# A change to a kernel

A Trainium2 kernel in raw Bass. Each change is traced through the code before it is run; then its result is given, and at the end why.

## The inputs

From the reference program:

~~~python
kernel_name = 'mk_adaln_d2_jaxref_r8_752c05'
~~~

The reference program's inputs, by name, type and shape:

~~~text
L0_attn_x: float32 [8, 512, 128]
L0_attn_in_proj_w: float32 [772, 128]
L0_attn_conv_w: float32 [512, 4]
L0_attn_conv_b: float32 [512]
L0_attn_dt_bias: float32 [4]
L0_attn_A_log: float32 [4]
L0_attn_D: float32 [4]
L0_attn_norm_w: float32 [256]
L0_attn_out_proj_w: float32 [128, 256]
L0_ffn_gate_w: float32 [8, 128]
L0_ffn_W1: float32 [8, 128, 128]
L0_ffn_b1: float32 [8, 128]
L0_ffn_W2: float32 [8, 128, 128]
L0_ffn_b2: float32 [8, 128]
L0_c: float32 [8, 128]
L0_wmod: float32 [128, 768]
L1_attn_Wq: float32 [128, 128]
L1_attn_bq: float32 [128]
L1_attn_Wk: float32 [128, 128]
L1_attn_bk: float32 [128]
L1_attn_Wv: float32 [128, 128]
L1_attn_bv: float32 [128]
L1_attn_Wo: float32 [128, 128]
L1_attn_bo: float32 [128]
L1_ffn_Wr: float32 [8, 128]
L1_ffn_br: float32 [8]
L1_ffn_W1: float32 [8, 512, 128]
L1_ffn_b1: float32 [8, 512]
L1_ffn_W2: float32 [8, 128, 512]
L1_ffn_b2: float32 [8, 128]
L1_ffn_gamma: float32 [128]
L1_ffn_beta: float32 [128]
L1_c: float32 [8, 128]
L1_wmod: float32 [128, 768]
~~~

## The kernel

This version passes the check below. Parts that the changes do not touch are left out, as marked.

~~~python
from contextlib import ExitStack
import concourse.bass as bass
from concourse import mybir
P = 128
F32 = mybir.dt.float32
F32R = mybir.dt.float32r
I32 = mybir.dt.int32
U32 = mybir.dt.uint32
ALU = mybir.AluOpType
ACT = mybir.ActivationFunctionType
AX = mybir.AxisListType
NB = 8
SEQ = 512
NC = SEQ // P
NT = NB * NC
D = 128
DI = 256
NH = 4
HD = DI // NH
NTAP = 4
NE = 8
FF = 512
NG = FF // P
EPS = 1e-5
CAP = int(1.25 * NB * SEQ / NE)
NTOK = NB * SEQ
REGION = NTOK + P
TILES = 2 * NTOK // P + NE
ROW = D + 4
class Chip:
    def __init__(self, nc, a, ctx):
        self.nc, self.a, self.ctx = nc, a, ctx
        self.bank = [ctx.enter_context(nc.psum_tensor(f"bank{i}", [P, 512], F32)) for i in range(8)]
        self.S = {}
        self.base = {}
        self.retired = []
        sb = lambda name, shape, dt=F32: ctx.enter_context(nc.sbuf_tensor(name, shape, dt))
        self.x = sb("x", [P, NT, D])
        self.h_all = sb("h_all", [P, NB, SEQ])
        self.ident = sb("ident", [P, P])
        self.ones = sb("ones", [P, P])
        self.half_neg = sb("half_neg", [P, NC])
        self.eps = sb("eps", [P, NC])
# ... lines 44 to 46 left out
        self.gate_rows = sb("gate_rows", [P, 3, NB, D])
        self.lg = sb("lg", [P, NT, NE])
# ... lines 49 to 55 stand in the diff
        self.attn_b = sb("attn_b", [P, 2])
        self.bv = sb("bv", [P, D])
        self.bo = sb("bo", [P, D])
        self.wr = sb("wr", [P, NE])
# ... lines 60 to 73 stand in the diff
        for n in counting_on:
            old, stands_at = self.retired.pop(0) if self.retired else (None, 0)
            self.S[n] = self.S[old] if old else self.ctx.enter_context(self.nc.semaphore(n))
            self.base[n] = stands_at
    def wait(self, e, name, n):
        if not isinstance(n, int) or n > 0:
            e.wait_ge(self.S[name], n + self.base[name] if name in self.base else n)
    def alone(self, e, s):
        if not isinstance(s, int):
            e.nop(nofuse=True)
def bc3(ap, n, m):
    return ap.rearrange("p (h o) -> p h o", o=1).broadcast_to([P, n, m])
def conditioning(nc, k, a, ctx, spare):
    x, ident, ones, mod, rows0, gate_rows = k.x, k.ident, k.ones, k.mod, k.rows0, k.gate_rows
    bank, S = k.bank, k.S
    k.sems(("c_in", "x_in", "aw_in", "c_tanh", "c_dve", "c_mm", "c_mod", "c_gate", "c_row_mm", "c_ev_a", "c_ev_d", "c_set"))
    sb = lambda name, shape, dt=F32: ctx.enter_context(nc.sbuf_tensor(name, shape, dt))
# ... lines 91 to 98 left out
    def start_sp(sp):
        for dst, key in ((cT[:], "cT"), (wmod, "wmod"), (pick, "pick"), (ident[:], "ident")):
            sp.dma_start(dst, a[key]).then_inc(S["c_in"], 16)
        sp.dma_start(x[:], a["x"].rearrange("b (c p) d -> p (b c) d", p=P)).then_inc(S["x_in"], 16)
        for dst, key in ((k.attn_w, "attn_w"), (k.attn_b, "attn_b"), (k.bv, "bv"), (k.bo, "bo"), (k.wr, "wr"), (k.br, "br"), (k.iota, "iota")):
# ... lines 104 to 109 left out
    def start_act(act):
        ac = nc.scalar
# ... lines 112 to 117 left out
        for b in range(NB):
            act.wait_ge(S["c_row_mm"], 2 * b + 2)
            src = bank[2 + 2 * (b % 3)]
# ... lines 121 to 126 left out
        def step(ins):
            n[0] += 1
            ins.then_inc(S["c_dve"], 1)
            dve.wait_ge(S["c_dve"], n[0])
# ... lines 131 to 133 left out
        step(v.scalar_tensor_tensor(out=cu[:], in0=cu[:], scalar=1.0, in1=cT[:], op0=ALU.add, op1=ALU.mult))
# ... lines 135 to 140 left out
        step(v.scalar_tensor_tensor(out=gates, in0=sign, scalar=1.0, in1=size, op0=ALU.subtract, op1=ALU.mult))
# ... lines 142 to 153 left out
        t_ = nc.tensor
# ... lines 155 to 174 left out
def mixer(nc, chip, a):
    x, h_all, ident, mod, ones, lg, ix, rows0, bank, S = (
        chip.x, chip.h_all, chip.ident, chip.mod, chip.ones, chip.lg, chip.ix, chip.rows0, chip.bank, chip.S)
    half_neg, eps, wait, alone = chip.half_neg[:, 0:1], chip.eps[:, 0:1], chip.wait, chip.alone
    with ExitStack() as ctx:
        def sb(name, shape, dt=F32):
            return ctx.enter_context(nc.sbuf_tensor(name, shape, dt))
# ... lines 182 to 226 left out
        yz = sb("yz", [P, 2, DI]); ysq = sb("ysq", [P, DI]); ss = sb("ss", [P, 2, 1]); sse = sb("sse", [P, 2, 1]); rr = sb("rr", [P, 2, 1])
        yt = sb("yt", [P, 2, DI])
# ... lines 229 to 235 stand in the diff
            "d_abs", "d_exp", "d_ln", "d_dt", "d_dta", "d_da", "d_tr", "d_tz", "d_scan", "d_tr2", "d_cum", "d_mm", "d_tot",
            "s_xc", "s_tr", "s_g", "s_bc", "s_xb", "s_lt", "s_mt", "s_xdt", "s_xdw", "s_xd",
# ... lines 238 to 242 left out
        FIRST, LAST = -9, NT + 3
        def slots(e, body):
# ... lines 245 to 256 left out
        def bc3(ap, n, m):
            return ap.rearrange("p (h o) -> p h o", o=1).broadcast_to([P, n, m])
        @block.sync
        def _(sp):
            start_sp(sp)
            for dst, key in ((wstage[:, 0, :], "w_xbc"), (cwb, "conv_w"), (wz[:], "w_zdt"), (conv_b[:], "conv_b"), (dt_b[:], "dt_b"),
                             (a_log[:], "a_log"), (d_bc[:], "d_bc"), (norm_w[:], "norm_w"), (wo[:], "w_out"),
                             (gw[:], "gate_w"), (ident4[:], "ident4"), (sel[:], "sel"), (sel127[:], "sel127")):
# ... lines 265 to 270 stand in the diff
            g = nc.gpsimd
            n = [0]
            def step(ins):
                n[0] += 1
                ins.then_inc(S["set_pool"], 1)
                pool.wait_ge(S["set_pool"], n[0])
# ... lines 277 to 280 left out
            pool.wait_ge(S["w_in"], 16 * 13)
# ... lines 282 to 294 left out
            def body(s, b, c, has):
# ... lines 296 to 442 left out
            def step(ins):
                n[0] += 1
                ins.then_inc(S["set_dve"], 1)
                dve.wait_ge(S["set_dve"], n[0])
# ... lines 447 to 698 left out
    chip.retired = [(n, NT) for n in (
        "ln1_stats", "ln1_mv", "ln1_ve", "ln1_rs", "ln1_xn", "res_1", "res_2", "h_staged", "f_mm", "f_t", "z_mm", "z_act", "z_dt", "z_s",
        "s_xc", "s_tr", "s_g", "s_bc", "s_xb", "s_lt", "s_mt", "s_xdt", "s_xdw", "s_xd", "s_ymm", "s_smm", "s_sd", "s_y3", "s_yz",
        "s_ss", "s_sse", "s_rr", "t_y", "t_h2", "o_mm", "o_x", "ln2_stats", "ln2_mv", "ln2_ve", "ln2_rs", "ln2_xn",
        "r_mm", "r_lg", "r_mx", "r_mi")]
def l0_experts(nc, k, a):
    x, h_all, ones, lg, ix, bank, S = k.x, k.h_all, k.ones, k.lg, k.ix, k.bank, k.S
    wait, alone = k.wait, k.alone
    k.sems(("g_step", "g_cnt", "g_flag", "g_in", "g_sh", "g_exp", "g_comb", "g_hmm", "g_hev", "g_ymm", "g_acc", "g_gated", "g_x"))
    with ExitStack() as ctx:
        sb = lambda name, shape, dt=F32: ctx.enter_context(nc.sbuf_tensor(name, shape, dt))
# ... lines 710 to 712 left out
        w1 = sb("g_w1", [P, NE, D]); w2 = sb("g_w2", [P, NE, D]); b1 = sb("g_b1", [P, NE]); b2 = sb("g_b2", [1, NE, D])
        ht = sb("g_ht", [P, 2, SEQ]); acc = sb("g_acc_sb", [P, 2, NC, D]); gated = sb("g_gated_sb", [P, NC, D])
# ... lines 715 to 722 left out
            def step(ins):
                n[0] += 1
                ins.then_inc(S["g_step"], 1)
                dve.wait_ge(S["g_step"], n[0])
# ... lines 727 to 801 left out
        def _(pe):
# ... lines 803 to 805 left out
            with pe.If(any_expert_kept(pe)):
                pe.wait_ge(S["g_in"], 64)
                def hidden(b, e):
                    wait(pe, "g_hev", b * NE + e)
                    t_.matmul(bank[e % 2][:], w1[:, e, :], h_all[:, b, :], start=True, stop=True).then_inc(S["g_hmm"], 1)
                def sequence(b):
                    hidden(b, 0)
                    for e in range(NE):
                        wait(pe, "g_hev", b * NE + e + 1)
                        wait(pe, "g_acc", (b * NE + e) * NC)
                        for c in range(NC):
                            y = bank[4 + e % 2][:, c * P:c * P + P]
                            t_.matmul(y, ht[:, e % 2, c * P:c * P + P], w2[:, e, :], start=True, stop=False)
                            mm = t_.matmul(y, ones[0:1, :], b2[:, e, :], start=False, stop=True)
# ... lines 820 to 825 left out
def attention(nc, k, a):
    x, h_all, ident, mod, lg, bank, S = k.x, k.h_all, k.ident, k.mod, k.lg, k.bank, k.S
    wait, alone = k.wait, k.alone
# ... lines 829 to 833 left out
    with ExitStack() as ctx:
        sb = lambda name, shape, dt=F32: ctx.enter_context(nc.sbuf_tensor(name, shape, dt))
# ... lines 836 to 847 left out
        ediff = sb("ediff", [P, NC]); mk = sb("mk", [P, 2, NC, NE]); ms = sb("ms", [P, NC, NE]); rk = sb("rk", [P, NC, NE]); base = sb("base", [P, NC + 1, NE])
        mr = sb("mr", [P, 2, NC, NE]); posf = sb("posf", [P, 2, NC]); pos = sb("pos", [P, 2, NC], I32); wa = sb("wa", [P, NC])
        row = sb("row", [P, NC, 2, ROW]); scaled = sb("scaled", [P, NC, D])
        dest = sb("dest", [P, NT, 2], I32); tri = sb("tri", [P, P])
        h4_rows = h_all[:].rearrange("p b (c d) -> p (b c) d", c=NC)
        wq, wk, wv, wo = (k.attn_w[:, i, :] for i in range(4))
        block = ctx.enter_context(nc.Block())
        def run(e, body):
# ... lines 856 to 858 left out
            body(2, True, True, True, True)
            with e.Fori(3, NB - 1) as s:
                body(s, True, True, True, True)
            body(NB - 1, False, True, True, True)
            body(NB, False, False, True, True)
            body(NB + 1, False, False, False, True)
        def rows(s):
            return bass.ds(s * NC, NC)
        @block.sync
        def _(sp):
# ... lines 869 to 880 stand in the diff
            g.memset(row[:], 0.0)
            g.tensor_scalar(bq[:], k.attn_b[:, 0:1], 0.125, None, ALU.mult).then_inc(S["a_set"], 1)
            pool.wait_ge(S["a_set"], 1)
            def body(s, A, B, C, Q):
                if A:
                    wait(pool, "a_mv", NC * (s + 2))
                    g.tensor_tensor(ve_a[:], mv_a[:].rearrange("p c t -> p (c t)")[:, 1::2], k.eps[:], ALU.add).then_inc(S["a_ve"], 1)
                    wait(pool, "a_ve", s + 2)
                    g.tensor_tensor(rs_a[:], ve_a[:], k.half_neg[:], ALU.pow).then_inc(S["a_rs"], 1)
                if B:
                    wait(pool, "bo_x", s)
                    alone(pool, s)
                    g.tensor_tensor(bog[:], k.bo[:], k.gate_rows[:, 1, s, :], ALU.mult).then_inc(S["bog"], 1)
                    wait(pool, "bog", s + 1)
                    wait(pool, "a_xn", NC * (s + 1))
                    alone(pool, s)
                    g.tensor_tensor(x[:, rows(s), :], x[:, rows(s), :], bog[:].rearrange("p (o d) -> p o d", o=1).broadcast_to([P, NC, D]),
                                    ALU.add).then_inc(S["bo_x"], 1)
                    wait(pool, "op_mm", s)
                    alone(pool, s)
                    g.tensor_tensor(wog[:], wo, k.gate_rows[:, 1, s, :], ALU.mult).then_inc(S["wo_g"], 1)
                if C:
                    wait(pool, "b_mv", NC * s)
                    g.tensor_tensor(ve_b[:], mv_b[:].rearrange("p c t -> p (c t)")[:, 1::2], k.eps[:], ALU.add).then_inc(S["b_ve"], 1)
                    wait(pool, "b_ve", s)
# ... lines 906 to 912 stand in the diff
                        for i in range(2):
                            pool.indirect_dma_start(k.queue, bass.IndirectOffsetOnAxis(ap=pos[:, i, c:c + 1], axis=0),
                                                    row[:, c, i, :], None).then_inc(S["q_queued"], 16)
                if C:
                    wait(pool, "b_xn", NC * s)
                    alone(pool, s)
                    g.tensor_tensor(scaled[:], xn_b[:], k.moe_rows[:, s - 1, 1, :].rearrange("p (o d) -> p o d", o=1).broadcast_to([P, NC, D]),
                                    ALU.mult).then_inc(S["b_scaled"], 1)
                    wait(pool, "b_scaled", s)
                    wait(pool, "q_queued", 16 * 2 * NC * (s - 1))
                    alone(pool, s)
                    g.tensor_tensor(row[:, :, 0, 0:D], scaled[:], k.moe_rows[:, s - 1, 0, :].rearrange("p (o d) -> p o d", o=1).broadcast_to([P, NC, D]),
                                    ALU.add).then_inc(S["b_row"], 1)
            run(pool, body)
        @block.scalar
        def _(act):
            ac = nc.scalar
            act.wait_ge(S["a_set"], 1)
            def body(s, A, B, C, Q):
                if Q:
                    wait(act, "q_diff", s - 1)
                    ac.activation(ediff[:], ediff[:], ACT.Exp).then_inc(S["q_exp"], 1)
                if C:
                    wait(act, "ot_mm", s)
                    ac.activation(oT[:], bank[0][:], ACT.Copy).then_inc(S["ot_ev"], 1)
                if B:
                    wait(act, "q_mm", s + 1)
                    ac.activation(qT[:], bank[1][:], ACT.Identity, scale=0.125, bias=bq[:]).then_inc(S["q_ev"], 1)
                    wait(act, "k_mm", s + 1)
                    ac.activation(kT[:], bank[2][:], ACT.Identity, bias=k.attn_b[:, 1:2]).then_inc(S["k_ev"], 1)
                if Q:
                    wait(act, "b_row", s - 1)
                    alone(act, s)
                    ac.activation(row[:, :, 1, 0:D], row[:, :, 0, 0:D], ACT.Copy)
                    ac.activation(h4_rows[:, rows(s - 2), :], row[:, :, 0, 0:D], ACT.Copy).then_inc(S["b_rows"], 1)
                for c in range(NC):
                    if B:
                        wait(act, "sc_max", NC * s + c + 1)
                        ac.activation(pr[:, c, :], bank[5 + c % 2][:], ACT.Exp, bias=nmx[:, c:c + 1], accum_out=sm[:, c:c + 1]).then_inc(S["sc_exp"], 1)
                    if A and c == 1:
                        wait(act, "a_t", s + 2)
                        alone(act, s)
                        ac.activation(h3[:], bank[0][:], ACT.Identity, scale=mod[:, 1, 1, bass.ds(s + 1, 1)],
                                      bias=mod[:, 1, 0, bass.ds(s + 1, 1)]).then_inc(S["a_h"], 1)
                if C:
                    wait(act, "b_t", s)
                    alone(act, s)
                    ac.activation(h4[:], bank[1][:], ACT.Identity, scale=mod[:, 1, 4, bass.ds(s - 1, 1)],
                                  bias=mod[:, 1, 3, bass.ds(s - 1, 1)]).then_inc(S["b_h"], 1)
            run(act, body)
        @block.vector
        def _(dve):
# ... lines 965 to 968 left out
            def body(s, A, B, C, Q):
# ... lines 970 to 981 left out
                if C:
# ... lines 983 to 995 left out
                    for c in range(NC):
                        v.bn_aggr(mv_b[:, c, :], st_b[:, c, :]).then_inc(S["b_mv"], 1)
                for c in range(NC):
# ... lines 999 to 1002 left out
                    if A and c == 1:
                        wait(dve, "a_rs", s + 2)
                        wait(dve, "a_t", s + 1)
                        for c2 in range(NC):
                            v.tensor_scalar(xn_a[:, c2, :], x[:, (s + 1) * NC + c2, :], mv_a[:, c2, 0:1], rs_a[:, c2:c2 + 1],
                                            ALU.subtract, ALU.mult).then_inc(S["a_xn"], 1)
                    if C and c == 1:
                        wait(dve, "b_rs", s)
                        wait(dve, "b_t", s - 1)
                        for c2 in range(NC):
                            v.tensor_scalar(xn_b[:, c2, :], x[:, (s - 1) * NC + c2, :], mv_b[:, c2, 0:1], rs_b[:, c2:c2 + 1],
                                            ALU.subtract, ALU.mult).then_inc(S["b_xn"], 1)
                if B:
# ... lines 1016 to 1018 left out
                    wait(dve, "op_x", NC * s)
# ... lines 1020 to 1026 stand in the diff
                        wait(dve, "q_step", n[0])
                    wait(dve, "q_rank", s - 1)
# ... lines 1029 to 1032 left out
                    step(v.tensor_tensor(mr[:].rearrange("p i c e -> p i (c e)"), mk[:].rearrange("p i c e -> p i (c e)"),
                                         rk[:].rearrange("p (o c) e -> p o (c e)", o=1).broadcast_to([P, 2, NC * NE]), ALU.mult))
                    step(v.tensor_reduce(posf[:], mr[:], AX.X, ALU.add))
                    wait(dve, "q_queued", 16 * 2 * NC * (s - 2))
                    v.tensor_copy(pos[:], posf[:]).then_inc(S["q_pos"], 1)
                    v.tensor_copy(row[:, :, :, D:D + 1].bitcast(I32), dest[:, rows(s - 2), :].rearrange("p c (i o) -> p c i o", o=1)).then_inc(S["q_dest"], 1)
# ... lines 1039 to 1047 stand in the diff
                    v.tensor_tensor(lg4[:], bank[2][:, 0:NC * NE].rearrange("p (c e) -> p c e", c=NC),
                                    k.br[:].rearrange("p (o e) -> p o e", o=1).broadcast_to([P, NC, NE]), ALU.add).then_inc(S["b_lg"], 1)
# ... lines 1050 to 1057 left out
                    v.tensor_tensor(ediff[:].rearrange("p (c o) -> p c o", o=1), top[:, :, 1:2], top[:, :, 0:1], ALU.subtract).then_inc(S["q_diff"], 1)
# ... lines 1059 to 1062 left out
                    for i in range(2):
                        v.tensor_tensor(mk[:, i], topf[:, :, i:i + 1].broadcast_to([P, NC, NE]),
                                        k.iota[:].rearrange("p (o e) -> p o e", o=1).broadcast_to([P, NC, NE]), ALU.is_equal).then_inc(S["q_mask"], 1)
# ... lines 1066 to 1068 left out
            v.tensor_copy(k.filled[:], base[:, 0, :]).then_inc(S["q_filled"], 1)
            dve.wait_ge(S["q_filled"], 1)
        @block.tensor
        def _(pe):
            t_ = nc.tensor
            pe.wait_ge(S["l_in"], 48)
            def body(s, A, B, C, Q):
                if C:
                    wait(pe, "p_ev", NC * s)
                    wait(pe, "a_h", s + 1 if A or B else NB)
                    for i in range(NC):
                        mm = t_.matmul(bank[0][:], vv[:, i, :], pt[:, i, :], start=(i == 0), stop=(i == NC - 1))
                    mm.then_inc(S["ot_mm"], 1)
                if B:
                    wait(pe, "a_h", s + 1)
# ... lines 1084 to 1090 stand in the diff
                        mm = t_.matmul(bank[3][:, c * P:c * P + P], h3[:, c * P:c * P + P], wv, start=True, stop=True)
                    mm.then_inc(S["v_mm"], 1)
                if C:
# ... lines 1094 to 1096 left out
                    for c in range(NC):
                        mm = t_.matmul(bank[4][:, c * P:c * P + P], oT[:, c * P:c * P + P], wog[:], start=True, stop=True)
                    mm.then_inc(S["op_mm"], 1)
# ... lines 1100 to 1105 left out
                if A:
# ... lines 1107 to 1109 left out
                    for c in range(NC):
                        mm = t_.transpose(bank[0][:, c * P:c * P + P], xn_a[:, c, :], ident[:])
                    mm.then_inc(S["a_t"], 1)
# ... lines 1113 to 1118 left out
                if B:
                    for c in range(NC):
# ... lines 1121 to 1124 left out
                        for i in range(NC):
                            mm = t_.transpose(bank[7 if c % 2 == 0 else 3][:, i * P:i * P + P], pr[:, c, i * P:i * P + P], ident[:])
                        mm.then_inc(S["p_t"], 1)
                if C:
                    wait(pe, "b_xn", NC * s)
                    wait(pe, "q_ev", s + 1 if B else NB)
                    for c in range(NC):
                        mm = t_.transpose(bank[1][:, c * P:c * P + P], xn_b[:, c, :], ident[:])
                    mm.then_inc(S["b_t"], 1)
# ... lines 1134 to 1274 stand in the diff
            n = [0]
            def step(ins):
                n[0] += 1
# ... lines 1278 to 1285 stand in the diff
            step(v.tensor_reduce(tiles[:], over[:], AX.X, ALU.add))
            step(v.tensor_tensor_scan(ends[:], k.ones[:, 0:NE], tiles[:], 0.0, ALU.mult, ALU.add))
            step(v.tensor_scalar(skip[:], tiles[:], -float(P), float(REGION), ALU.mult, ALU.add))
            step(v.tensor_scalar(ends[:], ends[:], float(P), None, ALU.mult))
            step(v.tensor_tensor(past[:], bc3(tile_rows[:], TILES, NE), row(ends[:], TILES), ALU.is_ge))
            step(v.tensor_reduce(tile_f[:], past[:], AX.X, ALU.add))
            step(v.tensor_scalar(tile_f[:], tile_f[:], float(NE - 1), None, ALU.min))
            step(v.tensor_copy(tile_e[:], tile_f[:]))
            step(v.tensor_tensor(past[:], past[:], row(skip[:], TILES), ALU.mult))
            step(v.tensor_reduce(tile_r[:], past[:], AX.X, ALU.add))
# ... lines 1296 to 1383 stand in the diff
        mixer(nc, k, a)
# ... lines 1385 to 1389 left out
def _layouts(i):
# ... lines 1391 to 1406 left out
    return {
# ... lines 1408 to 1420 left out
        "ident": eye, "ident4": f(np.tile(eye, (1, NC))), "sel": f(sel.reshape(16, 16 * P)), "sel127": sel127,
# ... lines 1422 to 1435 left out
        "tile_rows": rep(np.arange(TILES, dtype=np.float32) * P),
# ... lines 1437 to 1453 left out
~~~

## The check

Each version is built for the chip and then run in the instruction-level simulator with its race detector on. The run must end, and the outputs must be finite and agree with the reference within bounds. A version can fail by a data race, a semaphore race, a deadlock, NaN or inf, wrong values, a read of memory that it has not written, or a refusal by the build. The simulator fills memory that was never written with NaN and refuses most reads of bytes that still belong to an earlier tile. The race detector takes semaphore waits and drains, with what follows from them, as order. Queue order serves between TensorE's matmuls and transposes, except in the row-tile case below; on another engine it does not order a compute instruction's write after an earlier compute instruction's read, whatever the distance. It also counts as data races, when nothing orders them, two engines on one PSUM bank and 32-partition quadrant, reads included; two matmuls from different row tiles of one tiling mode into one bank and quadrant; and two Pool instructions in which different Q7 cores both read or both write the same 16 partitions, the cores being counted from each operand's start partition. A wait on an engine's compute instruction covers its earlier compute instructions. Most reads of SBUF or PSUM bytes last written under another tensor's name are refused, padding included.

## Change 1, to the kernel above

~~~diff
--- before.py
+++ after.py
@@ -49,7 +49,6 @@
         self.ix = sb("ix", [P, NT, 2])
         self.iota = sb("iota", [P, NE])
         self.filled = sb("filled", [P, NE])
-        self.top_w = sb("top_w", [P, 2, NT])
         self.queue = nc.dram_tensor("queue", (NE * REGION + NE * P, ROW), F32).ap()
         self.results = nc.dram_tensor("results", (2 * NTOK + 2 * NE * P, D), F32).ap()
         self.attn_w = sb("attn_w", [P, 4, D])
@@ -60,14 +59,12 @@
         self.br = sb("br", [P, NE])
     def expert_weights(self, ctx):
         sb = lambda name, shape: ctx.enter_context(self.nc.sbuf_tensor(name, shape, F32))
-        self.w1 = sb("w1", [P, NE, FF])
+        self.w1 = sb("w1", [P, NE, FF + NG])
         self.w2 = sb("w2", [P, NE, NG, D])
-        self.b1 = sb("b1", [P, NE, FF])
         self.b2 = sb("b2", [P, NE, D])
         self.gamma, self.beta = sb("gamma", [P, D]), sb("beta", [P, D])
         self.gg, self.gb = sb("gg", [P, NB, D]), sb("gb", [P, NB, D])
-        self.starts, self.tile_rows, self.pad_at = sb("starts", [P, NE]), sb("tile_rows", [P, TILES]), sb("pad_at", [P, 1])
-        self.pad_rows = sb("pad_rows", [P, 2 * NE, ROW])
+        self.starts, self.tile_rows = sb("starts", [P, NE]), sb("tile_rows", [P, TILES])
     def sems(self, names, counting_on=()):
         for n in names:
             self.S[n] = self.ctx.enter_context(self.nc.semaphore(n))
@@ -229,7 +226,7 @@
         hc = sb("hc", [P, 2, P])
         lgc = sb("lgc", [P, 2, NE]); mx = sb("mx", [P, 2, NE]); mi = sb("mi", [P, 2, NE], U32)
         chip.sems((
-            "w_in", "set_pool", "set_dve", "set_act",
+            "w_in", "pad_in", "set_pool", "set_dve", "set_act",
             "pe_slot", "act_slot", "dve_slot", "pool_slot",
             "ln1_stats", "ln1_mv", "ln1_ve", "ln1_rs", "ln1_xn", "res_1", "res_2", "h_staged", "h_split", "h_split_hi",
             "f_mm", "f_v", "f_t", "z_mm", "z_act", "z_dt", "z_s",
@@ -265,6 +262,11 @@
                 sp.dma_start(dst, a[key]).then_inc(S["w_in"], 16)
             sp.wait_ge(S["w_in"], 16 * 13)
             sp.wait_ge(S["aw_in"], 16 * 7)
+            for e in range(NE):
+                sp.dma_start(chip.queue[e * REGION:(e + 1) * REGION, :].rearrange("(r p) w -> p r w", p=P),
+                             a["pad_rows"][:, e, :].rearrange("p (o w) -> p o w", o=1).broadcast_to([P, REGION // P, ROW])).then_inc(S["pad_in"], 16)
+            sp.dma_start(chip.queue[NE * REGION:, :].rearrange("(e p) r -> p e r", p=P), a["pad_rows"][:, NE:, :]).then_inc(S["pad_in"], 16)
+            sp.wait_ge(S["pad_in"], 16 * (NE + 1))
         @block.gpsimd
         def _(pool):
             start_pool(pool)
@@ -869,12 +871,12 @@
             for dst, key in ((dest[:], "dest"), (tri[:], "tri"), (k.filled[:], "queue_starts")):
                 sp.dma_start(dst, a[key]).then_inc(S["l_in"], 16)
             sp.wait_ge(S["l_in"], 48)
-            for dst, key in ((k.gamma, "gamma"), (k.beta, "beta"), (k.pad_rows, "pad_rows"), (k.starts, "queue_starts"), (k.tile_rows, "tile_rows"), (k.pad_at, "pad_at"),
-                             (k.w1, "w1"), (k.b1, "b1"), (k.w2, "w2"), (k.b2, "b2")):
-                sp.dma_start(dst[:], a[key]).then_inc(S["l_in"], 16)
-            sp.wait_ge(S["l_in"], 16 * 13)
-            sp.dma_start(k.queue[NE * REGION:, :].rearrange("(e p) r -> p e r", p=P), k.pad_rows[:, NE:, :]).then_inc(S["l_in"], 16)
-            sp.wait_ge(S["l_in"], 16 * 14)
+            for dst, src in ((k.gamma[:], a["gamma"]), (k.beta[:], a["beta"]), (k.starts[:], a["queue_starts"]), (k.tile_rows[:], a["tile_rows"]),
+                             (k.w1[:, :, 0:FF], a["w1"]), (k.w2[:], a["w2"]), (k.b2[:], a["b2"])):
+                sp.dma_start(dst, src).then_inc(S["l_in"], 16)
+            for e in range(NE):
+                sp.dma_start(k.w1[:, e, FF:], a["b1"][0, e].rearrange("(g p) -> p g", p=P), allow_slow_non_contiguous=True).then_inc(S["l_in"], 16)
+            sp.wait_ge(S["l_in"], 16 * 18)
         @block.gpsimd
         def _(pool):
             g = nc.gpsimd
@@ -906,7 +908,7 @@
                     g.tensor_tensor(rs_b[:], ve_b[:], k.half_neg[:], ALU.pow).then_inc(S["b_rs"], 1)
                 if Q:
                     wait(pool, "q_pos", s - 1)
-                    wait(pool, "q_dest", s - 1)
+                    wait(pool, "q_dest", 2 * (s - 1))
                     wait(pool, "b_rows", s - 1)
                     alone(pool, s)
                     for c in range(NC):
@@ -1020,7 +1022,7 @@
                     alone(dve, s)
                     v.reciprocal(rinv[:], sm[:]).then_inc(S["p_rinv"], 1)
                 if Q:
-                    n = [9 * (s - 2)]
+                    n = [8 * (s - 2)]
                     def step(ins):
                         n[0] = n[0] + 1
                         ins.then_inc(S["q_step"], 1)
@@ -1039,9 +1041,10 @@
                     wait(dve, "q_exp", s - 1)
                     v.tensor_scalar(wa[:], ediff[:], 1.0, None, ALU.add).then_inc(S["q_best"], 1)
                     wait(dve, "q_best", 2 * (s - 2) + 1)
-                    v.reciprocal(k.top_w[:, 0, rows(s - 2)], wa[:]).then_inc(S["q_best"], 1)
+                    v.reciprocal(row[:, :, 0, D + 1], wa[:]).then_inc(S["q_best"], 1)
                     wait(dve, "q_best", 2 * (s - 2) + 2)
-                    step(v.tensor_tensor(k.top_w[:, 1, rows(s - 2)], k.top_w[:, 0, rows(s - 2)], ediff[:], ALU.mult))
+                    v.tensor_tensor(row[:, :, 1, D + 1], row[:, :, 0, D + 1], ediff[:], ALU.mult).then_inc(S["q_dest"], 1)
+                    wait(dve, "q_dest", 2 * (s - 1))
                 if C:
                     wait(dve, "b_lg_mm", s)
                     alone(dve, s)
@@ -1084,7 +1087,7 @@
                     wait(pe, "b_h", s - 1)
                     t_.matmul(bank[1][:], wq, h3[:], start=True, stop=True).then_inc(S["q_mm"], 1)
                     wait(pe, "b_lg", s - 1)
-                    wait(pe, "q_step", 9 * (s - 2))
+                    wait(pe, "q_step", 8 * (s - 2))
                     t_.matmul(bank[2][:], wk, h3[:], start=True, stop=True).then_inc(S["k_mm"], 1)
                     wait(pe, "p_ev", NC * s)
                     for c in range(NC):
@@ -1134,141 +1137,116 @@
                     wait(pe, "b_h", s)
                     wait(pe, "k_ev", s + 1 if B else NB)
                     if Q:
-                        wait(pe, "q_step", 9 * (s - 2) + 6)
+                        wait(pe, "q_step", 8 * (s - 2) + 6)
                     for c in range(NC):
                         mm = t_.matmul(bank[2][:, c * NE:c * NE + NE], h4[:, c * P:c * P + P], k.wr[:], start=True, stop=True)
                     mm.then_inc(S["b_lg_mm"], 1)
             run(pe, body)
 def l1_experts(nc, k, a, out):
-    x, ident, bank, S, filled, w1, w2, b1, b2 = k.x, k.ident, k.bank, k.S, k.filled, k.w1, k.w2, k.b1, k.b2
-    wait, alone = k.wait, k.alone
+    x, ident, bank, S, filled, w1, w2, b2 = k.x, k.ident, k.bank, k.S, k.filled, k.w1, k.w2, k.b2
+    wait = k.wait
     UN = 8
-    k.sems(("e_step", "e_tab", "e_pad", "e_pads", "e_out")
-           + tuple(f"tile_in{i}" for i in range(UN)) + tuple(f"y_out{i}" for i in range(UN)) + ("y_in0", "y_in1"),
-           counting_on=("x_t", "x_ev", "h_mm", "h_ev", "ht_mm", "ht_ev", "y_mm", "y_ev",
-            "s_1", "s_2", "f_stats", "f_mv", "f_ve", "f_rs", "f_n", "f_x", "f_gg", "f_g", "f_x2"))
+    USED = 2 * NTOK // P + NE - 1
+    k.sems(("e_step", "e_tab", "e_out")
+           + tuple(f"tile_in{i}" for i in range(UN)) + tuple(f"y_out{i}" for i in range(UN)) + tuple(f"y_in{b}" for b in range(NB)),
+           counting_on=("x_t", "x_ev", "w_cp", "h_mm", "ht_a", "ht_d", "y_mm", "y_ev", "y_sc",
+            "t_sum", "f_stats", "f_mv", "f_ve", "f_rs", "f_nm", "f_n", "f_x", "f_gg", "f_g", "f_x2"))
     h4_rows = k.h_all[:].rearrange("p b (c d) -> p (b c) d", c=NC)
     with ExitStack() as ctx:
         sb = lambda name, shape, dt=F32: ctx.enter_context(nc.sbuf_tensor(name, shape, dt))
-        starts, tile_rows, pad_at, pad_rows, gg, gb = k.starts, k.tile_rows, k.pad_at, k.pad_rows, k.gg, k.gb
+        starts, tile_rows, gg, gb = k.starts, k.tile_rows, k.gg, k.gb
         count = sb("count", [P, NE]); over = sb("over", [P, NE, NT]); tiles = sb("tiles", [P, NE]); ends = sb("ends", [P, NE])
         skip = sb("skip", [P, NE]); past = sb("past", [P, TILES, NE]); tile_f = sb("tile_f", [P, TILES]); tile_e = sb("tile_e", [P, TILES], I32)
         tile_r = sb("tile_r", [P, TILES]); tile_at = sb("tile_at", [P, TILES], I32)
-        padf = sb("padf", [P, NE]); padi = sb("padi", [P, NE], I32)
-        xg = sb("xg", [P, UN, ROW]); xt = sb("xt", [P, 2, P]); hs = sb("hs", [P, 2, FF]); ht = sb("ht", [P, 2, FF]); ys = sb("ys", [P, UN, D])
-        yy = sb("yy", [P, 2, 2, NC, D]); acc = sb("acc", [P, NC, D]); tgt = sb("tgt", [P, 2, NC, D])
-        st = sb("st_f", [P, NC, 6]); mv = sb("mv_f", [P, 2, NC, 2]); ve = sb("ve_f", [P, NC]); rs = sb("rs_f", [P, 2, NC])
-        nn = sb("nn", [P, NC, D]); ng = sb("ng", [P, NC, D])
+        xg = sb("xg", [P, UN, ROW]); xt = sb("xt", [P, 2, P]); wc = sb("wc", [P, 2, FF + NG]); ht = sb("ht", [P, 2, FF])
+        ys = sb("ys", [P, UN, D]); yw = sb("yw", [P, UN, D])
+        yy = sb("yy", [P, NB, 2, NC, D])
+        st = sb("st_f", [P, 2, NC, 6]); mv = sb("mv_f", [P, 2, NC, 2]); ve = sb("ve_f", [P, 2, NC]); rs = sb("rs_f", [P, 2, NC]); nm = sb("nm_f", [P, 2, NC])
+        nn = sb("nn", [P, 2, NC, D]); ng = sb("ng", [P, 2, NC, D])
         block = ctx.enter_context(nc.Block())
-        def rounds(e, body):
-            for s in range(-2, UN):
-                body(s, s % UN, s // UN, lambda lag: 0 <= s - lag < TILES)
-            with e.Fori(1, TILES // UN - 1) as i:
-                for c in range(UN):
-                    body(i * UN + c, c, i, lambda lag: True)
-            for s in range(TILES - UN, TILES + 1):
-                body(s, s % UN, s // UN, lambda lag: 0 <= s - lag < TILES)
         def expert(e, t):
-            at = tile_e[0:1, t:t + 1] if isinstance(t, int) else tile_e[0:1, bass.ds(t, 1)]
-            return e.value_load(at, min_val=0, max_val=NE - 1)
+            return e.value_load(tile_e[0:1, t:t + 1], min_val=0, max_val=NE - 1)
         @block.sync
         def _(sp):
             sp.wait_ge(S["e_tab"], 1)
             sp.wait_ge(S["q_queued"], 16 * 2 * NT)
-            sp.wait_ge(S["e_pads"], 16 * NE)
-            def load(t, c, rnd):
-                wait(sp, f"y_out{c}", 16 * rnd)
-                at = tile_at[0:1, t:t + 1] if isinstance(t, int) else tile_at[0:1, bass.ds(t, 1)]
-                r = sp.value_load(at, min_val=0, max_val=(NE * REGION + NE * P) - P)
+            for t in range(USED):
+                c = t % UN
+                wait(sp, f"y_out{c}", 16 * (t // UN))
+                r = sp.value_load(tile_at[0:1, t:t + 1], min_val=0, max_val=(NE * REGION + NE * P) - P)
                 sp.dma_start(xg[:, c, :], k.queue[bass.ds(r, P), :]).then_inc(S[f"tile_in{c}"], 16)
             for c in range(UN):
-                load(c, c, 0)
-            with sp.Fori(1, TILES // UN) as i:
-                for c in range(UN):
-                    load(i * UN + c, c, i)
-            for c in range(UN):
-                sp.wait_ge(S[f"y_out{c}"], 16 * (TILES // UN))
+                sp.wait_ge(S[f"y_out{c}"], 16 * len(range(c, USED, UN)))
             rv = k.results[0:2 * NTOK, :].rearrange("(i t p) d -> p i t d", i=2, p=P)
             ov = out.rearrange("b (c p) d -> p (b c) d", p=P)
-            def bring(b, par, rnd):
-                wait(sp, "s_2", NC * (b - 1))
+            for b in range(NB):
                 for i in range(2):
-                    sp.dma_start(yy[:, par, i], rv[:, i, bass.ds(b * NC, NC), :]).then_inc(S[f"y_in{par}"], 16)
-            def send(b):
+                    sp.dma_start(yy[:, b, i], rv[:, i, b * NC:(b + 1) * NC, :]).then_inc(S[f"y_in{b}"], 16)
+            for b in range(NB):
                 wait(sp, "f_x2", b + 1)
-                sp.dma_start(ov[:, bass.ds(b * NC, NC), :], x[:, bass.ds(b * NC, NC), :]).then_inc(S["e_out"], 16)
-            bring(0, 0, 0)
-            bring(1, 1, 0)
-            with sp.Fori(1, NB // 2) as i:
-                for par in range(2):
-                    bring(2 * i + par, par, i)
-                    send(2 * i + par - 2)
-            send(NB - 2)
-            send(NB - 1)
+                sp.dma_start(ov[:, b * NC:(b + 1) * NC, :], x[:, b * NC:(b + 1) * NC, :]).then_inc(S["e_out"], 16)
             sp.wait_ge(S["e_out"], 16 * NB)
         @block.gpsimd
         def _(pool):
             g = nc.gpsimd
-            pool.wait_ge(S["e_pad"], 1)
-            for e in range(NE):
-                pool.indirect_dma_start(k.queue, bass.IndirectOffsetOnAxis(ap=padi[:, e:e + 1], axis=0), pad_rows[:, e, :], None).then_inc(S["e_pads"], 16)
-            def tile(s, c, i, has):
-                if has(1):
-                    cc = (c - 1) % UN
-                    wait(pool, "y_ev", s)
-                    alone(pool, s)
-                    pool.indirect_dma_start(k.results, bass.IndirectOffsetOnAxis(ap=xg[:, cc, D:D + 1].bitcast(I32), axis=0),
-                                            ys[:, cc, :], None).then_inc(S[f"y_out{cc}"], 16)
-                if c == 1 and (not isinstance(s, int) or 0 <= i < NB):
+            for t in range(USED):
+                c = t % UN
+                wait(pool, "y_sc", t + 1)
+                pool.indirect_dma_start(k.results, bass.IndirectOffsetOnAxis(ap=xg[:, c, D:D + 1].bitcast(I32), axis=0),
+                                        yw[:, c, :], None).then_inc(S[f"y_out{c}"], 16)
+                if t % UN == 1 and t // UN < NB:
+                    i = t // UN
                     g.tensor_tensor(gg[:, i, :], k.gamma[:], k.gate_rows[:, 2, i, :], ALU.mult)
                     g.tensor_tensor(gb[:, i, :], k.beta[:], k.gate_rows[:, 2, i, :], ALU.mult).then_inc(S["f_gg"], 1)
-                if c == UN // 2 and (not isinstance(s, int) or 0 <= i < NB):
+                if t % UN == UN // 2 and t // UN < NB:
+                    i = t // UN
                     wait(pool, "f_gg", i + 1)
-                    alone(pool, s)
-                    g.tensor_tensor(x[:, bass.ds(i * NC, NC), :], x[:, bass.ds(i * NC, NC), :],
+                    g.tensor_tensor(x[:, i * NC:(i + 1) * NC, :], x[:, i * NC:(i + 1) * NC, :],
                                     gb[:, i, :].rearrange("p (o d) -> p o d", o=1).broadcast_to([P, NC, D]), ALU.add).then_inc(S["f_x"], 1)
-            rounds(pool, tile)
-            pool.wait_ge(S["f_x"], NB)
-            def scale(i, par):
-                b = 2 * i + par
+            for b in range(NB):
+                q = b % 2
                 wait(pool, "f_mv", NC * (b + 1))
-                wait(pool, "f_rs", b)
-                wait(pool, "f_n", b - 1)
-                g.tensor_tensor(ve[:], mv[:, par].rearrange("p c t -> p (c t)")[:, 1::2], k.eps[:], ALU.add).then_inc(S["f_ve"], 1)
+                wait(pool, "f_nm", b - 1)
+                g.tensor_tensor(ve[:, q, :], mv[:, q].rearrange("p c t -> p (c t)")[:, 1::2], k.eps[:], ALU.add).then_inc(S["f_ve"], 1)
                 wait(pool, "f_ve", b + 1)
-                g.tensor_tensor(rs[:, par, :], ve[:], k.half_neg[:], ALU.pow).then_inc(S["f_rs"], 1)
-            def join(i, par):
-                b = 2 * i + par
-                wait(pool, "f_n", b + 1)
-                wait(pool, "f_x2", b)
-                alone(pool, i)
-                g.tensor_tensor(ng[:], nn[:], gg[:, b, :].rearrange("p (o d) -> p o d", o=1).broadcast_to([P, NC, D]), ALU.mult).then_inc(S["f_g"], 1)
-                wait(pool, "f_g", b + 1)
-                alone(pool, i)
-                g.tensor_tensor(x[:, bass.ds(b * NC, NC), :], x[:, bass.ds(b * NC, NC), :], ng[:], ALU.add).then_inc(S["f_x2"], 1)
-            scale(0, 0)
-            scale(0, 1)
-            join(0, 0)
-            with pool.Fori(1, NB // 2) as i:
-                scale(i, 0)
-                join(i - 1, 1)
-                scale(i, 1)
-                join(i, 0)
-            join(NB // 2 - 1, 1)
+                wait(pool, "f_n", NC * (b - 1))
+                g.tensor_tensor(rs[:, q, :], ve[:, q, :], k.half_neg[:], ALU.pow).then_inc(S["f_rs"], 1)
         @block.scalar
         def _(act):
             ac = nc.scalar
-            def tile(s, c, i, has):
-                p = c % 2
-                if has(-2):
-                    wait(act, "x_t", s + 3)
-                    wait(act, "h_mm", s + 1)
-                    ac.activation(xt[:, p, :], bank[p][:, 0:P], ACT.Copy).then_inc(S["x_ev"], 1)
-                if has(0):
-                    wait(act, "ht_mm", s + 1)
-                    wait(act, "y_mm", s - 1)
-                    ac.activation(ht[:, p, :], bank[4 + p][:], ACT.Relu).then_inc(S["ht_ev"], 1)
-            rounds(act, tile)
+            def turn(t):
+                wait(act, "x_t", t + 1)
+                wait(act, "h_mm", 2 * (t - 1))
+                ac.activation(xt[:, t % 2, :], bank[t % 2][:, 0:P], ACT.Copy).then_inc(S["x_ev"], 1)
+            def weigh(t):
+                c = t % UN
+                wait(act, "y_ev", t + 1)
+                wait(act, f"y_out{c}", 16 * (t // UN))
+                ac.activation(yw[:, c, :], ys[:, c, :], ACT.Copy, scale=xg[:, c, D + 1:D + 2]).then_inc(S["y_sc"], 1)
+            turn(0)
+            turn(1)
+            for t in range(-1, USED):
+                p = (t + 1) % 2
+                if t + 2 < USED and t >= 0:
+                    turn(t + 2)
+                if t >= 1:
+                    weigh(t - 1)
+                if t + 1 < USED:
+                    wait(act, "y_mm", t)
+                    wait(act, "w_cp", t + 2)
+                    wait(act, "h_mm", 2 * (t + 1) + 1)
+                    for g in range(NG // 2):
+                        ac.activation(ht[:, p, g * P:g * P + P], bank[2 + p][:, g * P:g * P + P], ACT.Relu,
+                                      bias=wc[:, p, FF + g:FF + g + 1]).then_inc(S["ht_a"], 1)
+            weigh(USED - 1)
+            for b in range(NB):
+                q = b % 2
+                wait(act, "f_nm", b + 1)
+                wait(act, "t_sum", b + 1)
+                wait(act, "f_g", b - 1)
+                for c in range(NC):
+                    ac.activation(nn[:, q, c, :], bank[b % 4][:, c * P:c * P + P], ACT.Identity,
+                                  scale=rs[:, q, c:c + 1], bias=nm[:, q, c:c + 1]).then_inc(S["f_n"], 1)
         @block.vector
         def _(dve):
             v = nc.vector
@@ -1278,8 +1256,6 @@
                 ins.then_inc(S["e_step"], 1)
                 dve.wait_ge(S["e_step"], n[0])
             row = lambda ap, m: ap.rearrange("p (o e) -> p o e", o=1).broadcast_to([P, m, NE])
-            step(v.tensor_scalar(padf[:], filled[:], pad_at[:], None, ALU.add))
-            v.tensor_copy(padi[:], padf[:]).then_inc(S["e_pad"], 1)
             step(v.tensor_tensor(count[:], filled[:], starts[:], ALU.subtract))
             step(v.tensor_tensor(over[:], bc3(count[:], NE, NT),
                                  tile_rows[:, 0:NT].rearrange("p (o t) -> p o t", o=1).broadcast_to([P, NE, NT]), ALU.is_gt))
@@ -1296,88 +1272,107 @@
             step(v.tensor_tensor(tile_r[:], tile_r[:], tile_rows[:], ALU.add))
             v.tensor_copy(tile_at[:], tile_r[:]).then_inc(S["e_tab"], 1)
             dve.wait_ge(S["e_tab"], 1)
-            def tile(s, c, i, has):
-                p = c % 2
-                if has(-1):
-                    e = expert(dve, s + 1)
-                    wait(dve, "h_mm", s + 2)
-                    wait(dve, "ht_mm", s)
-                    v.tensor_tensor(hs[:, 1 - p, :], bank[3 - p][:], b1[:, e, :], ALU.add).then_inc(S["h_ev"], 1)
-                if has(1):
-                    e = expert(dve, s - 1)
-                    wait(dve, "y_mm", s)
-                    cc = (c - 1) % UN
-                    wait(dve, f"y_out{cc}", 16 * (i if c else i - 1))
-                    alone(dve, s)
-                    v.tensor_tensor(ys[:, cc, :], bank[7 - p][:, 0:D], b2[:, e, :], ALU.add).then_inc(S["y_ev"], 1)
-            rounds(dve, tile)
-            def gather(i, par):
-                b = 2 * i + par
-                wait(dve, f"y_in{par}", 32 * (i + 1))
-                wait(dve, "s_2", NC * b)
+            def bring(t):
+                p = t % 2
+                e = expert(dve, t)
+                wait(dve, "h_mm", 2 * (t - 1))
+                wait(dve, "ht_a", (NG // 2) * (t - 1))
+                wait(dve, "ht_d", (NG // 2) * (t - 1))
+                v.tensor_copy(wc[:, p, :], w1[:, e, :]).then_inc(S["w_cp"], 1)
+            bring(0)
+            bring(1)
+            for t in range(-1, USED):
+                p = (t + 1) % 2
+                if t >= 0 and t + 2 < USED:
+                    bring(t + 2)
+                if t + 1 < USED:
+                    wait(dve, "y_mm", t)
+                    wait(dve, "w_cp", t + 2)
+                    wait(dve, "h_mm", 2 * (t + 2))
+                    for g in range(NG // 2, NG):
+                        v.tensor_scalar(ht[:, p, g * P:g * P + P], bank[2 + p][:, g * P:g * P + P], wc[:, p, FF + g:FF + g + 1], 0.0,
+                                        ALU.add, ALU.max).then_inc(S["ht_d"], 1)
+                if t >= 0:
+                    c = t % UN
+                    e = expert(dve, t)
+                    wait(dve, "y_mm", t + 1)
+                    wait(dve, "y_sc", t - UN + 1)
+                    v.tensor_tensor(ys[:, c, :], bank[4 + t % 2][:, 0:D], b2[:, e, :], ALU.add).then_inc(S["y_ev"], 1)
+            def stats(b):
+                q = b % 2
+                wait(dve, "t_sum", b + 1)
+                wait(dve, "f_rs", b - 1)
                 for c in range(NC):
-                    v.scalar_tensor_tensor(out=acc[:, c, :], in0=yy[:, par, 0, c, :], scalar=k.top_w[:, 0, bass.ds(b * NC + c, 1)],
-                                           in1=h4_rows[:, b * NC + c, :], op0=ALU.mult, op1=ALU.add).then_inc(S["s_1"], 1)
-                wait(dve, "s_1", NC * (b + 1))
-                wait(dve, "f_n", b - 1)
+                    v.bn_stats(st[:, q, c, :], bank[b % 4][:, c * P:c * P + P]).then_inc(S["f_stats"], 1)
+                wait(dve, "f_stats", NC * (b + 1))
                 for c in range(NC):
-                    v.scalar_tensor_tensor(out=tgt[:, par, c, :], in0=yy[:, par, 1, c, :], scalar=k.top_w[:, 1, bass.ds(b * NC + c, 1)],
-                                           in1=acc[:, c, :], op0=ALU.mult, op1=ALU.add).then_inc(S["s_2"], 1)
-                wait(dve, "s_2", NC * (b + 1))
-                wait(dve, "f_mv", NC * b)
-                alone(dve, i)
-                for c in range(NC):
-                    v.bn_stats(st[:, c, :], tgt[:, par, c, :]).then_inc(S["f_stats"], 1)
-                wait(dve, "f_stats", NC * (b + 1))
-                alone(dve, i)
-                for c in range(NC):
-                    v.bn_aggr(mv[:, par, c, :], st[:, c, :]).then_inc(S["f_mv"], 1)
-            def norm(i, par):
-                b = 2 * i + par
+                    v.bn_aggr(mv[:, q, c, :], st[:, q, c, :]).then_inc(S["f_mv"], 1)
+            def shift(b):
+                q = b % 2
                 wait(dve, "f_rs", b + 1)
-                wait(dve, "f_g", b)
-                for c in range(NC):
-                    ins = v.tensor_scalar(nn[:, c, :], tgt[:, par, c, :], mv[:, par, c, 0:1], rs[:, par, c:c + 1], ALU.subtract, ALU.mult)
-                ins.then_inc(S["f_n"], 1)
-            gather(0, 0)
-            gather(0, 1)
-            norm(0, 0)
-            with dve.Fori(1, NB // 2) as i:
-                gather(i, 0)
-                norm(i - 1, 1)
-                gather(i, 1)
-                norm(i, 0)
-            norm(NB // 2 - 1, 1)
+                wait(dve, "f_mv", NC * (b + 1))
+                wait(dve, "f_n", NC * (b - 1))
+                v.scalar_tensor_tensor(out=nm[:, q, :], in0=mv[:, q].rearrange("p c t -> p (c t)")[:, 0::2], scalar=-1.0, in1=rs[:, q, :],
+                                       op0=ALU.mult, op1=ALU.mult).then_inc(S["f_nm"], 1)
+            def join(b):
+                q = b % 2
+                wait(dve, "f_n", NC * (b + 1))
+                wait(dve, "f_gg", NB)
+                v.tensor_tensor(ng[:, q], nn[:, q], gg[:, b, :].rearrange("p (o d) -> p o d", o=1).broadcast_to([P, NC, D]), ALU.mult).then_inc(S["f_g"], 1)
+                wait(dve, "f_g", b + 1)
+                wait(dve, "f_x", NB)
+                v.tensor_tensor(x[:, b * NC:(b + 1) * NC, :], x[:, b * NC:(b + 1) * NC, :], ng[:, q], ALU.add).then_inc(S["f_x2"], 1)
+            stats(0)
+            for b in range(NB):
+                if b + 1 < NB:
+                    stats(b + 1)
+                shift(b)
+                if b >= 1:
+                    join(b - 1)
+            join(NB - 1)
         @block.tensor
         def _(pe):
             t_ = nc.tensor
             pe.wait_ge(S["e_tab"], 1)
-            def tile(s, c, i, has):
-                p = c % 2
-                if has(-2):
-                    c2 = (c + 2) % UN
-                    wait(pe, f"tile_in{c2}", 16 * (i + 1 if c < UN - 2 else i + 2))
-                    wait(pe, "x_ev", s + 1)
-                    t_.transpose(bank[p][:, 0:P], xg[:, c2, 0:D], ident[:]).then_inc(S["x_t"], 1)
-                if has(-1):
-                    e = expert(pe, s + 1)
-                    wait(pe, "x_ev", s + 2)
-                    wait(pe, "h_ev", s)
-                    t_.matmul(bank[3 - p][:], xt[:, 1 - p, :], w1[:, e, :], start=True, stop=True).then_inc(S["h_mm"], 1)
-                if has(0):
-                    wait(pe, "h_ev", s + 1)
-                    wait(pe, "ht_ev", s - 1)
-                    for g in range(NG):
-                        mm = t_.transpose(bank[4 + p][:, g * P:g * P + P], hs[:, p, g * P:g * P + P], ident[:])
-                    mm.then_inc(S["ht_mm"], 1)
-                if has(1):
-                    e = expert(pe, s - 1)
-                    wait(pe, "ht_ev", s)
-                    wait(pe, "y_ev", s - 2)
-                    for g in range(NG):
-                        mm = t_.matmul(bank[7 - p][:, 0:D], ht[:, 1 - p, g * P:g * P + P], w2[:, e, g, :], start=(g == 0), stop=(g == NG - 1))
-                    mm.then_inc(S["y_mm"], 1)
-            rounds(pe, tile)
+            def turn(t):
+                c = t % UN
+                wait(pe, f"tile_in{c}", 16 * (t // UN + 1))
+                wait(pe, "x_ev", t - 1)
+                t_.transpose(bank[t % 2][:, 0:P], xg[:, c, 0:D], ident[:]).then_inc(S["x_t"], 1)
+            def hidden(t):
+                p = t % 2
+                wait(pe, "x_ev", t + 1)
+                wait(pe, "w_cp", t + 1)
+                wait(pe, "ht_a", (NG // 2) * (t - 1))
+                wait(pe, "ht_d", (NG // 2) * (t - 1))
+                for g in range(NG):
+                    mm = t_.matmul(bank[2 + p][:, g * P:g * P + P], wc[:, p, g * P:g * P + P], xt[:, p, :], start=True, stop=True)
+                    if g % 2:
+                        mm.then_inc(S["h_mm"], 1)
+            turn(0)
+            turn(1)
+            hidden(0)
+            for t in range(USED):
+                p = t % 2
+                if t + 2 < USED:
+                    turn(t + 2)
+                if t + 1 < USED:
+                    hidden(t + 1)
+                e = expert(pe, t)
+                wait(pe, "ht_a", (NG // 2) * (t + 1))
+                wait(pe, "ht_d", (NG // 2) * (t + 1))
+                wait(pe, "y_ev", t - 1)
+                for g in range(NG):
+                    mm = t_.matmul(bank[4 + p][:, 0:D], ht[:, p, g * P:g * P + P], w2[:, e, g, :], start=(g == 0), stop=(g == NG - 1))
+                mm.then_inc(S["y_mm"], 1)
+            for b in range(NB):
+                pe.wait_ge(S[f"y_in{b}"], 32)
+                wait(pe, "f_n", NC * (b - 3))
+                wait(pe, "f_mv", NC * (b - 3))
+                whole = lambda ap: ap.rearrange("p c d -> p (c d)")
+                t_.matmul(bank[b % 4][:], ident[:], whole(h4_rows[:, b * NC:(b + 1) * NC, :]), start=True, stop=False)
+                t_.matmul(bank[b % 4][:], ident[:], whole(yy[:, b, 0]), start=False, stop=False)
+                t_.matmul(bank[b % 4][:], ident[:], whole(yy[:, b, 1]), start=False, stop=True).then_inc(S["t_sum"], 1)
 def build_program(nc, a, out):
     with ExitStack() as ctx:
         k = Chip(nc, a, ctx)
~~~

### Trace

1. Hunks, in order.
- `top_w` is removed. `w1` widens to `FF + NG` = 516 columns. `b1`, `pad_at` and `pad_rows` leave SBUF.
- The mixer gets semaphore `pad_in`. SP now fills the DRAM `queue` from `a["pad_rows"]` there.
- Attention's SP loads change: biases go into `w1[:, e, FF:]`, and `l_in` ends at 16*18.
- `q_dest` now counts 2 per slot and `q_step` 8. The weights go to `row[..., D + 1]`.
- `l1_experts` is unrolled over `USED` = 71 tiles. New names are `wc`, `yw`, `nm`, `w_cp`, `ht_a`, `ht_d`, `y_sc`, `t_sum`, `f_nm` and `y_in0..7`. The hidden layer uses banks 2 and 3, y uses 4 and 5, and the final sums use 0 to 3.

2. Queue prefill. REGION = 4096 + 128 = 4224, so each expert DMA writes 33 blocks of 128 rows, and the tail DMA writes 8 blocks from `pad_rows[:, NE:]`. That makes nine DMAs, and `sp.wait_ge(S["pad_in"], 16 * (NE + 1))` waits for 144. The full count means that all data has landed, so the writes are over before SP leaves the block. The destinations are disjoint. Only the source repeats, which the Trainium skill's DMA page allows.

3. Attention loads. `l_in`: 3 first, then 7, then 8 gives 18, and the wait is 16*18. `w1[:, :, 0:FF]` and `w1[:, e, FF:]` are disjoint. In `"(g p) -> p g"`, bias element g*128+p lands on partition p at column FF+g, where `wc[:, p, FF + g:FF + g + 1]` expects it. The runs are 4 bytes, 512 elements per DMA, far below the descriptor limit.

4. `q_dest`. Slot s=2 increments once on the dest copy and once on the product, giving 2 = 2*(s-1). Pool waits for 2*(s-1), so both columns are in place before the indirect DMAs read `row`. The writes to column D+1 follow DVE's `wait(dve, "q_queued", 16 * 2 * NC * (s - 2))`, so the former slot's DMA reads are over. One step was removed, turning 9 into 8 in `n`, in both PE waits and in the +6 wait. The removed step came after the tensor_reduce, near the end of the slot. Part of the step list is left out, but the constants agree with each other.

5. Tile count. The assignments number 8192 = 64 full tiles, and rounding eight experts up adds at most 7, so 71 tiles suffice. `len(range(c, 71, 8))` is 9 for c=0..6 and 8 for c=7, which matches the `y_out` increments.

6. Space. `expert_weights` loses 16384 (`b1`) + 8448 (`pad_rows`) bytes and more. `l1_experts` gains 24576 for `yy`, 4096 for `yw`, 4096 for `nn`/`ng`, and loses 6144 for `acc`/`tgt`. Net growth is about 2 KiB; the total cannot be formed. Plain new semaphores grow by five, and that total is left out too.

7. Progress of the pipeline. PE runs turn(0), turn(1), hidden(0). ACT's turn(0) and turn(1) need x_t 1 and 2 and h_mm at most 0. DVE's bring(0) and bring(1) need nothing positive. hidden(0) needs x_ev 1 and w_cp 1. At PE t=0, turn(2) needs x_ev 1, hidden(1) needs x_ev 2 and w_cp 2, and y(0) needs ht_a 2 and ht_d 2, which come from both engines' t=-1 trips. At ACT t=0, turn(2) needs x_t 3 and h_mm 2, both reached. At t=1, weigh(0) needs y_ev 1, which DVE gives at t=0 after y_mm 1. A middle trip, t=30, has the same offsets. At the end, ACT's `weigh(70)` needs y_ev 71 and Pool then needs y_sc 71. No cycle appears.

8. Do the hidden-layer reads keep to themselves in PSUM? PE writes all four column blocks of one bank:
`mm = t_.matmul(bank[2 + p][:, g * P:g * P + P], ...)` with `if g % 2: mm.then_inc(S["h_mm"], 1)`.
For tile 0, h_mm becomes 1 after g=1 and 2 after g=3. Each block is 128 fp32 = 512 bytes, so the four make up the single 2 KiB bank 2, over all 128 partitions.

9. ACT for tile 0 (t=-1) waits on y_mm -1 (nothing), w_cp 1 and `wait(act, "h_mm", 2 * (t + 1) + 1)` = 1. It then reads `bank[2][:, 0:128]`. PE may still be writing g=2 and g=3 into bank 2. Could another wait hold ACT until h_mm is 2? w_cp 1 comes from DVE's bring(0), before any hidden matmul. No wait stands in PE between g=1 and g=2 either. The columns differ, but the Trainium skill's PSUM page says that a TensorE write and a ScalarE read collide per bank and quadrant, disjoint columns included. Nothing orders the two.

10. ACT against DVE, same bank. DVE waits for h_mm 2 and reads `bank[2][:, 256:512]` for g=2,3. ACT's reads of g=0,1 give ht_a. DVE at t=-1 waits on w_cp 1 and h_mm 2, with no wait on ht_a 1 or 2; ACT does not wait on ht_d. So two readers share bank 2 over all quadrants unordered, and reads against reads count. This recurs in bank 3 for tile 1 (ACT h_mm 3, DVE h_mm 4) and through tile 70 (141 and 142).

11. Other banks. y in bank 4+p: PE at tile t waits for y_ev t-1, which covers DVE's read of tile t-2. Transposes in bank t%2 wait for x_ev t-1. These close.

12. Final sums. PE for b=0 writes bank 0, last read by ACT's turn(70); hidden(70) waited for x_ev 71, which covers that. Banks 2 and 3 were released by ht_a and ht_d before the last y. DVE's bn_stats follow t_sum. ACT's reads follow f_nm, which comes after DVE's bn_stats in the same bank. For b=4, PE waits for f_n 4 and f_mv 4. The accumulation starts with `start=True` over the whole bank. These are ordered.

13. Weighing. Arithmetic and counts hold, and no deadlock was found. The first fault is at tile 0 of `l1_experts`: bank 2 is read by ACT after h_mm 1 while PE's g=2,3 writes are unordered with it, and ACT and DVE reads of that bank are unordered too. The lack of order holds on every schedule, so the race detector should report a PSUM bank conflict.

Verdict before the run: it fails with a data race (chance of passing: 4 in 100).

### Result

The version failed with a data race.

~~~text
PsumBankConflict: PSUM bank conflict (core 0): Activation READ(bank2) and the earlier PE WRITE(bank2) both use PSUM bank 2, partitions 0-31, and nothing orders them: the earlier instruction is PE instruction #1591 and engine Activation is only synchronized with PE instructions through #1589.
Prior Instruction I-12948 :  PE Matmult out=[dt.float32@bank2_set+384:[[512, 128], [1, 128]]] in=[dt.float32@xt_set:[[256, 128], [1, 128]], dt.float32@wc_set+384:[[1032, 128], [1, 128]]] start_tensor_calc=True stop_tensor_calc=True tile_size=(128, 128) tile_position=(0, 0)  update:S[h_mm]++1
Current Instruction I-8959 : ACT Activation wait:S[h_mm]>=1 out=[dt.float32@ht_set:[[1024, 128], [1, 128]]] in=[dt.float32@bank2_set:[[512, 128], [1, 128]], dt.float32@wc_set+512:[[1032, 128], [1, 1]], 1, 0] func=ActivationFunctionType.Relu  update:S[ht_a]++1
~~~

## Trying a fix

Step 9 found this fault. ACT I-8959, released by h_mm>=1, reads bank2 while PE I-12948, the g=3 matmul, writes it. A repair must give ACT's and DVE's halves separate banks, for both tile parities; banks 6 and 7 stand unused here.

~~~diff
--- before.py
+++ after.py
@@ -1291,5 +1291,5 @@
                     wait(dve, "h_mm", 2 * (t + 2))
                     for g in range(NG // 2, NG):
-                        v.tensor_scalar(ht[:, p, g * P:g * P + P], bank[2 + p][:, g * P:g * P + P], wc[:, p, FF + g:FF + g + 1], 0.0,
+                        v.tensor_scalar(ht[:, p, g * P:g * P + P], bank[6 + p][:, g * P:g * P + P], wc[:, p, FF + g:FF + g + 1], 0.0,
                                         ALU.add, ALU.max).then_inc(S["ht_d"], 1)
                 if t >= 0:
@@ -1347,5 +1347,5 @@
                 wait(pe, "ht_d", (NG // 2) * (t - 1))
                 for g in range(NG):
-                    mm = t_.matmul(bank[2 + p][:, g * P:g * P + P], wc[:, p, g * P:g * P + P], xt[:, p, :], start=True, stop=True)
+                    mm = t_.matmul(bank[(2 if g < NG // 2 else 6) + p][:, g * P:g * P + P], wc[:, p, g * P:g * P + P], xt[:, p, :], start=True, stop=True)
                     if g % 2:
                         mm.then_inc(S["h_mm"], 1)
~~~

ACT then reads only banks 2 and 3, whose two matmuls the odd h_mm count covers; DVE reads only banks 6 and 7 after the even count. PE reuses each pair behind ht_a and ht_d of tile t-2. No count or tensor changes. The remaining risk is a fault hidden behind the first one, in the final sums or in left-out layouts such as the pad rows; the printed waits there appear to close. Chance of passing: 88 in 100.

The patched version passed the check.

The simulator run confirms that the bank split clears the conflict; it was not run on a chip. The patch is a cure with no added wait; it gives up two spare banks. "A repair must give ACT's and DVE's halves separate banks" says too much: with one shared bank, a wait by ACT for the even `h_mm` count, and a wait that orders the ACT and DVE reads, would meet the rule too. "DVE reads only banks 6 and 7" and "ACT then reads only banks 2 and 3" hold for the hidden layer alone: DVE also reads `bank[4 + t % 2]`, ACT `bank[t % 2]`, and both read `bank[b % 4]`. Neither hunk was tested alone.

## Why change 1 failed

The deciding rule, given by the check and on the Trainium skill's PSUM page, goes by bank and 32-partition quadrant, not by columns. Before the change one matmul filled `bank[3 - p][:]`, its own completion raised `h_mm`, and DVE alone read the bank. By that page a chip would be harmed whenever the accesses overlap: status 1004, with wrong read data likely.

The trace in hindsight. The forecast before the failing run was right; steps 8 and 9 decided it. Step 1 has one false item: it lists "y_in0..7" among the new names, but `y_in0` and `y_in1` stood before, so six are new; step 6's growth of five plain semaphores recounts correctly. Step 4 counts one wait twice: the diff changes two PE waits on `q_step`, and the +6 wait is one of them. Step 10's ACT and DVE read pair is a true second fault by the check's rule, though no run reported it; the patched version removes it too. Step 4's place for the removed step and step 6's totals rested partly on left-out lines. The patched version's pass settles, for the simulator, the doubts on space, semaphore count and progress.

To carry over. When a PSUM bank's columns are split between two reading engines with a semaphore increment partway through the writes, check that each read is ordered against every write to that bank and quadrant, whatever the columns, and that the two readers are ordered or keep to different banks or quadrants.
